# A change to a kernel

A Trainium2 kernel in raw Bass. Each change is traced through the code before it is run; then its result is given, and at the end why.

## The inputs

From the reference program:

~~~python
kernel_name = 'mk_conv_attn_hybrid_d2_conv_nchw768_r4_b6fe8a'
~~~

The reference program's inputs, by name, type and shape:

~~~text
x: float32 [4, 192, 16, 16]
L0_conv_w1: float32 [2, 8, 24, 24]
L0_conv_b1: float32 [2, 8, 24]
L0_conv_w2: float32 [2, 8, 24, 24]
L0_conv_b2: float32 [2, 8, 24]
L1_attn_w_qkv: float32 [192, 576]
L1_attn_b_qkv: float32 [576]
L1_attn_w_proj: float32 [192, 192]
L1_attn_b_proj: float32 [192]
L1_ffn_w_gate: float32 [192, 16]
L1_ffn_expert_bias: float32 [16]
L1_ffn_wg: float32 [16, 192, 384]
L1_ffn_wu: float32 [16, 192, 384]
L1_ffn_wd: float32 [16, 384, 192]
L1_ffn_swg: float32 [192, 384]
L1_ffn_swu: float32 [192, 384]
L1_ffn_swd: float32 [384, 192]
~~~

## The kernel

This version passes the check below. Parts that the changes do not touch are left out, as marked.

~~~python
from contextlib import ExitStack
import numpy as np
import concourse.bass as bass
from concourse import mybir
F32 = mybir.dt.float32
BF16 = mybir.dt.bfloat16
F16 = mybir.dt.float16
F32R = mybir.dt.float32r
I32 = mybir.dt.int32
U32 = mybir.dt.uint32
ALU = mybir.AluOpType
ACT = mybir.ActivationFunctionType
AX = mybir.AxisListType
B, C, H, W = 4, 192, 16, 16
N = H * W
TOK = B * N
NT = TOK // 128
CH = C // 2
WF = W // 2 + 1
MODES = H * WF
MA = 80
MB = MODES - MA
BLK = 24
GC = 2 * BLK
GROUPS = C // GC
IM = 64
LAMBDA = 0.01
HEADS, HD = 12, 16
HPT = HEADS // 2
SCALE = HD ** -0.5
E, TOPK, FF = 16, 2, 384
FC = FF // 128
TILE = 128
TILES = (TOK * TOPK + E * (TILE - 1)) // TILE
SURE = TOK * TOPK // TILE
PAIRS = (TILES - 1) // 2
assert SURE % 2 == 0 and TILES % 2 == 1
SLOTS = TILES * TILE
GU = 2 * 2 * FF
DN = FC * C
EXTRA = 13200
SPLIT = 2 * 2 * 2 * TILE + 3 * 2 * 2 * FF
LATE = 14
EPS = 1e-5
HALVES = (range(0, NT // 2), range(NT // 2, NT))
NORM_PARTS = (range(0, NT - 2), range(NT - 2, NT))
WQ = 4 * 128 + C
BIAS_SET = 5
MEMBER_STEP = 5 + 2 * NT + 3
def constants():
# ... lines 51 to 63 left out
    f = np.concatenate([
# ... lines 65 to 67 left out
        np.tile(np.arange(128), (128, 1)),
        p[:, None] + 128 * np.repeat(np.arange(NT), TOPK)[None, :],
        masks,
        np.tile(128 * np.arange(32), (128, 1)),
    ], 1).astype(np.float32)
    before = (p[:, None] < p[None, :]) * 1.0
# ... lines 74 to 76 left out
F_FWD = 0
F_INV = F_FWD + 2 * 2 * MODES
F_IDENT = F_INV + 3 * N
F_IOTA = F_IDENT + 128
F_TOKEN = F_IOTA + 128
F_MASK = F_TOKEN + NT * TOPK
F_TILE0 = F_MASK + HPT
F_ALL = F_TILE0 + 32
def program(nc, a, out):
    ctx = ExitStack()
    with ctx:
        def sb(name, shape, dt=F32):
            return ctx.enter_context(nc.sbuf_tensor(name, shape, dt))
        def sem(name):
            return ctx.enter_context(nc.semaphore(name))
        xhat_rows = nc.dram_tensor("xhat_rows", [TOK, C], F32).ap()
        slot_rows = nc.dram_tensor("slot_rows", [SLOTS, C], F32).ap()
# ... lines 94 to 96 left out
        ident = table(F_IDENT, F_IOTA)
# ... lines 98 to 101 left out
        before, ones, upto = cb[:, 0:128], cb[:, 128:256], cb[0:E, 256:256 + E]
# ... lines 103 to 105 left out
        tok = sb("tok", [128, NT, C])
        tok_b = sb("tok_b", [128, NT, C])
        with nc.sbuf_tensor("rounded", [128, E * GU + EXTRA], F32R) as rounded:
            pass
        with nc.sbuf_tensor("before_split", [128, E * GU + EXTRA - SPLIT], F32), nc.sbuf_tensor("split", [128, SPLIT], F32R) as split:
            pass
        main = sb("main", [128, E * GU + EXTRA])
        at = [(E - LATE) * GU]
        def carve(cols, start=None):
            at[0] = (at[0] if start is None else start) + cols
            assert at[0] <= E * GU + EXTRA, at[0]
            return main[:, at[0] - cols:at[0]]
        def carve_r(cols):
            carve(cols)
            return rounded[:, at[0] - cols:at[0]]
# ... lines 121 to 142 left out
        assert at[0] >= spectral_end
        negmax = carve(2 * 2 * (CH + HPT)).rearrange("p (t q f) -> p t q f", t=2, q=2)
        v_sb = carve(2 * 2 * HEADS * 32).rearrange("p (s k h d) -> p s k h d", s=2, k=2, h=HEADS)
        probs_flat = carve(2 * 8 * N)
        assert at[0] <= E * GU
        carve(0, after_xT)
        probs = probs_flat.rearrange("p (s k h n) -> p s k h n", s=2, k=2, h=4)
        o_sb = carve(2 * 3 * N).rearrange("p (s j n) -> p s j n", s=2, j=3)
        xhat = probs_flat[:, 0:NT * C].rearrange("p (t c) -> p t c", t=NT)
        recip = carve(2 * N).rearrange("p (s n) -> p s n", s=2)
        den = recip
        stats = carve(NT * 6).rearrange("p (t s) -> p t s", t=NT)
        meanvar = carve(NT * 2).rearrange("p (t s) -> p t s", t=NT)
        std = carve(NT)
        rstd = carve(NT)
        eps_col = sb("eps_col", [128, 1])[:, :]
        warm = sb("warm", [128, 1])[:, :]
        ended_act = sb("ended_act", [128, 1])[:, :]
        ended_dve = sb("ended_dve", [128, 1])[:, :]
        wqkv_raw = carve(2 * WQ).rearrange("p (k n) -> p k n", k=2)
        wqkv = [carve_r(2 * WQ).rearrange("p (k n) -> p k n", k=2) for _ in range(2)]
        wproj = carve(3 * C).rearrange("p (j n) -> p j n", j=3)
        bproj = carve(C)
        x2T = carve(B * 2 * N, E * GU).rearrange("p (b k n) -> p b k n", b=B, k=2)
        xhat2 = carve(NT * C).rearrange("p (t c) -> p t c", t=NT)
        assert at[0] <= after_xT
        carve(0, after_xT)
        hid_s = carve(FC * 512).rearrange("p (f n) -> p f n", f=FC)
        silu_s = [carve(512) for _ in range(2)]
        weight = carve(NT * TOPK).rearrange("p (t k) -> p t k", t=NT)
        slot_i = carve(NT * TOPK).bitcast(I32)
# ... lines 174 to 206 left out
        xgT = [split[:, i * 512:(i + 1) * 512].rearrange("p (s k n) -> p s k n", s=2, k=2) for i in range(2)]
        w_gate = [split[:, 1024 + i * 4 * FF:1024 + (i + 1) * 4 * FF].rearrange("p (s k f) -> p s k f", s=2, k=2) for i in range(2)]
        w_up = [split[:, 1024 + (8 + 2 * i) * FF:1024 + (10 + 2 * i) * FF].rearrange("p (k f) -> p k f", k=2) for i in range(2)]
        y_back = carve(NT * TOPK * C, 0).rearrange("p (t k c) -> p t k c", t=NT, k=TOPK)
        out_T = carve(B * 2 * N).rearrange("p (b k n) -> p b k n", b=B, k=2)
        gu_e = lambda e: main[0:CH, bass.ds(e * GU, GU)].rearrange("p (k f) -> p k f", k=2)
        gate_or_up_e = lambda e, m: gu_e(e)[:, :, m * FF:(m + 1) * FF]
        dn_e = lambda e: down_all[:, bass.ds(e * DN, DN)].rearrange("p (k c) -> p k c", k=FC)
        bank = [ctx.enter_context(nc.psum_tensor(f"bank{i}", [128, 512], F32)) for i in range(8)]
        names = """ld_fwd ld_const ld_w1 ld_w2 ld_res ld_attn ld_qkv ld_shared ld_experts ld_late
        zeroed w_zeroed w_split bias_zeroed eps_set negated
        spec_done spec_act spec_dve hid_done hid_ready y_done y_clipped y_ready img_done img_ready
        tok_done tok_ready tok_b_ready stats_ready mv_ready std_ready rstd_ready xhat_ready
        xT_done xT_high xT_low qk_done v_done q_high q_low k_high k_low k_masked_pool k_masked_dve v_ready smax_done smax_ready rT_done qmax_ready
        st_done exp_ready pv_done recip_ready den_ready norm_ready proj_done attn_ready
        stats2 mv2 std2 rstd2 xhat2_ready xhat2_stored x2T_done x2T_ready
        logits_done exp_logit_ready route rank_done count_done base_done end_done inv_done
        padded_ready ended_ready is_part_ready is_tile_ready id_tile_ready expert_ready used_ready loop_act loop_dve rows_zeroed slot_token_ready
        sg_done su_done silu_s_ready hid_s_ready shared_done shared_ready
        xg_done xgT_high xgT_low w_gate_high w_gate_low w_up_high w_up_low gate_done up_done silu_ready hidden_ready hT_done hT_ready down_done y_out_ready
        mixed half_mixed outT_done outT_ready stored""".split()
        S = {n: sem(n) for n in names}
        ld_pix = [sem(f"ld_pix{b}") for b in range(B)]
        gathered = [sem(f"gathered{p}") for p in range(2)]
        y_stored = [sem(f"y_stored{p}") for p in range(2)]
        back = [sem(f"back{i}") for i in range(NT)]
        block = ctx.enter_context(nc.Block())
        def one_head_keys(engine, b, part, t):
            return engine.tensor_tensor(k_sb[part][:, b % 2, t], k_all[part][:, t, :].bitcast(F32).unsqueeze(1).broadcast_to([128, HPT, N]),
                                        mask.unsqueeze(2).broadcast_to([128, HPT, N]), ALU.mult)
        def loop_pairs(engine, step, skipped=None):
# ... lines 238 to 240 left out
            used = engine.value_load(used_i[0:1, 0:1], min_val=SURE, max_val=TILES)
            with engine.Fori(SURE // 2, PAIRS - 1) as i:
                with engine.If(used > 2 * i):
                    step(2 * i, 0, i)
                    step(2 * i + 1, 1, i)
                if skipped:
                    with engine.Else():
                        skipped(False)
            with engine.If(used > 2 * (PAIRS - 1)):
                for t in range(2 * (PAIRS - 1), TILES):
                    step(t, t % 2, t // 2)
            if skipped:
                with engine.Else():
                    skipped(True)
        def shared_banks(u):
            return ((0, 2), (1, 3), (6, 7))[u % FC]
        def max_bank(n):
            return bank[2 + n % 3 if n < 12 else n % 2][:, :]
        def max_units(b, u):
            upto = lambda v: max(0, min(12, -(-12 * (v - 3) // 7)))
            return range(upto(u), upto(u + 1)) if b + 1 < B else range(0)
        def spectrum_units():
            for pair in range(2):
                for b in range(2 * pair, 2 * pair + 2):
                    yield bank[(3 * pair + b % 2) % 4][0:MA, 0:2 * C], y_low[0:MA, b].rearrange("p q r c -> p (q r c)")
                yield bank[(3 * pair + 2) % 4][:, 0:2 * C], y_high[:, 2 * pair:2 * pair + 2, :].rearrange("p b c -> p (b c)")
        def load_pixels(queue, b):
            queue.dma_start(pix[:, b, 0:2 * C].rearrange("p (k c) -> p k c", k=2),
                            a["x"][b].rearrange("c h w -> (c h w)").rearrange("(k p c) -> p k c", k=2, p=128)).then_inc(ld_pix[b], 16)
        def load_blocks(queue, dst, src, sem):
            for k in range(2):
                i, o = slice(BLK * k, BLK * k + BLK), slice(BLK * k, BLK * k + BLK)
                im = slice(IM + BLK * k, IM + BLK * k + BLK)
                block_k = src.rearrange("r (q k) i o -> k r i q o", k=2)[k]
                for r in range(2):
                    queue.dma_start(dst[i, :, r, o], block_k[r]).then_inc(sem, 16)
                    queue.dma_start(dst[im, :, 1 - r, o], block_k[r]).then_inc(sem, 16)
        @block.sync
        def _(sp):
# ... lines 280 to 308 left out
            sp.dma_start(shared_dn[:, :].rearrange("p (k c) -> p k c", k=FC),
                         a["swd"].rearrange("(k p) c -> p k c", k=FC)).then_inc(S["ld_shared"], 16)
            for e in range(E - LATE):
                sp.dma_start(gu_e(e)[:, :, 0:FF], a["wg"][e].rearrange("(k p) f -> p k f", k=2)).then_inc(S["ld_experts"], 16)
                sp.dma_start(gu_e(e)[:, :, FF:], a["wu"][e].rearrange("(k p) f -> p k f", k=2)).then_inc(S["ld_experts"], 16)
            for e in range(E):
                sp.dma_start(dn_e(e), a["wd"][e].rearrange("(k p) c -> p k c", k=FC)).then_inc(S["ld_experts"], 16)
            sp.wait_ge(S["w_zeroed"], 5)
            for t in range(SURE, TILES, 2):
# ... lines 318 to 327 left out
            def store(t, p):
                sp.wait_ge(S["y_out_ready"], t + 1)
                sp.dma_start(slot_rows[bass.ds(t * TILE, TILE), :], y_out[:, p, :]).then_inc(y_stored[p], 16)
            def skipped(last):
                sp.sem_inc(y_stored[0], 32 if last else 16)
                sp.sem_inc(y_stored[1], 16)
# ... lines 334 to 343 left out
        def _(pool):
            nc.gpsimd.memset(w1, 0.0).then_inc(S["zeroed"], 1)
            nc.gpsimd.memset(b1, 0.0).then_inc(S["zeroed"], 1)
            nc.gpsimd.memset(w2, 0.0).then_inc(S["zeroed"], 1)
            nc.gpsimd.memset(pix[:, :, 2 * C:], 0.0).then_inc(S["zeroed"], 1)
            pool.wait_ge(S["zeroed"], 4)
            nc.gpsimd.memset(b1[32:IM, :], 1.0).then_inc(S["zeroed"], 1)
            pool.wait_ge(S["zeroed"], 5)
            nc.gpsimd.memset(wqkv_raw, 0.0).then_inc(S["w_zeroed"], 1)
            nc.gpsimd.memset(wproj, 0.0).then_inc(S["w_zeroed"], 1)
            nc.gpsimd.memset(wgate[:, :, :], 0.0).then_inc(S["w_zeroed"], 1)
            pool.wait_ge(S["w_zeroed"], 3)
            nc.gpsimd.memset(wqkv_raw[CH:CH + 1, 1, 256:512].rearrange("p (t n) -> p t n", t=2)[:, :, CH:CH + HPT], 1.0).then_inc(S["w_zeroed"], 1)
            pool.wait_ge(S["w_zeroed"], 4)
            nc.gpsimd.memset(shared_gu[CH:, :], 0.0).then_inc(S["w_zeroed"], 1)
            pool.wait_ge(S["w_zeroed"], 5)
            for i, (part, value) in enumerate(((xT[0][CH:, :, :, :], 0.0), (xT[0][CH:CH + 1, :, 1, :], 1.0), (xT[1][CH:, :, :, :], 0.0),
                                               (v_sb, 1.0), (negmax, 0.0))):
                nc.gpsimd.memset(part.bitcast(F32), value).then_inc(S["bias_zeroed"], 1)
                pool.wait_ge(S["bias_zeroed"], i + 1)
            pool.wait_ge(S["tok_ready"], B)
            pool.wait_ge(S["ld_attn"], 8 * 16)
            nc.gpsimd.tensor_tensor(tok_b[:, :, :], tok[:, :, :],
                                    bproj[:, :].unsqueeze(1).broadcast_to([128, NT, C]), ALU.add).then_inc(S["tok_b_ready"], 1)
            for b in range(B):
                if b >= 2:
                    pool.wait_ge(S["st_done"], 12 * (b - 1))
                for part, t in ((0, 0), (1, 0), (1, 1)):
                    pool.wait_ge(S["k_high"] if part == 0 else S["k_low"], b + 1)
                    one_head_keys(nc.gpsimd, b, part, t).then_inc(S["k_masked_pool"], 1)
            pool.wait_ge(S["v_done"], B)
            pool.wait_ge(S["k_masked_pool"], 3 * B)
            nc.gpsimd.memset(x2T[CH:, :, :, :], 0.0).then_inc(S["bias_zeroed"], 1)
            pool.wait_ge(S["bias_zeroed"], BIAS_SET + 1)
            nc.gpsimd.memset(x2T[CH:CH + 1, :, 1, :], 1.0).then_inc(S["bias_zeroed"], 1)
            for t in range(NT):
                pool.wait_ge(S["xhat2_ready"], t + 1)
                pool.dma_start(xhat_rows[128 * t:128 * t + 128, :], xhat2[:, t, :]).then_inc(S["xhat2_stored"], 16)
            pool.wait_ge(S["is_tile_ready"], 1)
            nc.gpsimd.tensor_tensor(id_tile, is_tile, token_id.unsqueeze(2).broadcast_to([128, NT * TOPK, 32]), ALU.mult).then_inc(S["id_tile_ready"], 1)
            pool.wait_ge(S["xhat2_stored"], 16 * NT)
            pool.wait_ge(S["slot_token_ready"], 1)
            def gather(t):
                if t >= 2:
                    pool.wait_ge(S["xg_done"], t - 1)
                pool.indirect_dma_start(xg[:, t % 2, :], None, xhat_rows,
                                        bass.IndirectOffsetOnAxis(ap=slot_token[:, t:t + 1], axis=0)).then_inc(gathered[t % 2], 16)
            for t in range(SURE + 2):
                gather(t)
            pool.wait_ge(S["expert_ready"], 2)
            used = pool.value_load(used_i[0:1, 0:1], min_val=SURE, max_val=TILES)
            for t in range(SURE + 2, TILES, 2):
                with pool.If(used > t - 2):
                    for tt in range(t, min(t + 2, TILES)):
                        gather(tt)
            pool.wait_ge(y_stored[0], 16 * ((TILES + 1) // 2))
            pool.wait_ge(y_stored[1], 16 * (TILES // 2))
            for t in range(NT):
                for k in range(TOPK):
# ... lines 403 to 406 left out
        def _(act):
# ... lines 408 to 414 left out
            for b in range(B):
                act.wait_ge(S["spec_done"], 2 * b + 1)
                act.activation(spec[:, 0:2, b * MODES:(b + 1) * MODES],
                               bank[2 * b % 4][:, 0:2 * MODES].rearrange("p (q m) -> p q m", q=2), ACT.Copy).then_inc(S["spec_act"], 1)
            act.wait_ge(S["ld_w1"], 10 * 16)
            for v in range(2 * GROUPS):
                bp, q = v // GROUPS, v % GROUPS
                act.wait_ge(S["hid_done"], v + 1)
                act.activation(hid[:, q, bp * 2 * MODES:(bp + 1) * 2 * MODES],
                               bank[4 + v % 4][:, 0:2 * MODES], ACT.Relu, bias=b1[:, q:q + 1]).then_inc(S["hid_ready"], 1)
            act.wait_ge(S["eps_set"], 1)
            act.activation(warm, eps_col, ACT.Sqrt)
            def token_major(s):
                pair, h = s // 2, s % 2
                act.wait_ge(S["tok_done"], s + 1)
                dst = tok[:, 4 * pair + h:4 * pair + h + 3:2, :].rearrange("p b (g i) -> p b g i", i=3)
                src = bank[s][:, 0:3 * 128].rearrange("p (i b g) -> p b g i", i=3, b=2)
                act.activation(dst, src, ACT.Copy).then_inc(S["tok_ready"], 1)
            def deviations(tiles, mv, std_sem):
                act.wait_ge(S[mv], tiles.stop)
                act.activation(std[:, tiles.start:tiles.stop], meanvar[:, tiles.start:tiles.stop, 1], ACT.Sqrt, bias=eps_col).then_inc(S[std_sem], 1)
            def xT_high(b):
                act.wait_ge(S["xT_done"], b + 1)
                act.activation(xT[0][0:CH, b, :, :], bank[4 + b][0:CH, :].rearrange("p (k n) -> p k n", k=2), ACT.Copy).then_inc(S["xT_high"], 1)
            def high_parts(b):
                act.wait_ge(S["qk_done"], b + 1)
                if b >= 1:
                    act.wait_ge(S["k_masked_pool"], 3 * b)
                    act.wait_ge(S["k_masked_dve"], b)
                act.activation(k_all[0], bank[1][:, :].rearrange("p (t n) -> p t n", t=2), ACT.Copy).then_inc(S["k_high"], 1)
                if b >= 2:
                    act.wait_ge(S["st_done"], 12 * (b - 1))
                act.activation(q_sb[0][:, b % 2], bank[0][:, :].rearrange("p (t n) -> p t n", t=2), ACT.Copy).then_inc(S["q_high"], 1)
            def values(b):
                if b == 0:
                    act.wait_ge(S["bias_zeroed"], BIAS_SET)
                act.wait_ge(S["v_done"], b + 1)
                if b >= 2:
                    act.wait_ge(S["pv_done"], 3 * (b - 1))
                act.activation(v_sb[:, b % 2, :, :, 0:HD],
                               bank[5][:, 0:2 * C].rearrange("p (k h d) -> p k h d", k=2, d=HD), ACT.Copy).then_inc(S["v_ready"], 1)
            def tokens_for_experts(b):
                act.wait_ge(S["x2T_done"], b + 1)
                act.activation(x2T[0:CH, b, :, :], bank[b % 2][0:CH, :].rearrange("p (k n) -> p k n", k=2), ACT.Copy).then_inc(S["x2T_ready"], 1)
            def shared_silu(u):
                act.wait_ge(S["sg_done"], u + 1)
                if u >= 2:
                    act.wait_ge(S["hid_s_ready"], u - 1)
                act.activation(silu_s[u % 2], bank[shared_banks(u)[0]][:, :], ACT.Silu).then_inc(S["silu_s_ready"], 1)
            for s in range(2):
                token_major(s)
            deviations(HALVES[0], "mv_ready", "std_ready")
            for b in range(2):
                xT_high(b)
            for s in range(2, 4):
                token_major(s)
            deviations(HALVES[1], "mv_ready", "std_ready")
            high_parts(0)
            values(0)
            for b in range(2, B):
                xT_high(b)
            act.activation(warm, eps_col, ACT.Exp)
            for b in range(B):
                if b + 1 < B:
                    high_parts(b + 1)
                    values(b + 1)
                for j in range(3):
                    quad = 3 * b + j
                    if quad >= 2:
                        act.wait_ge(S["pv_done"], quad - 1)
                    for u in range(4):
                        n = 4 * quad + u
                        act.wait_ge(S["st_done"], n + 1)
                        act.activation(probs[:, quad % 2, u // 2, 2 * (u % 2):2 * (u % 2) + 2, :],
                                       bank[2 + n % 3][:, :].rearrange("p (h n) -> p h n", h=2), ACT.Exp).then_inc(S["exp_ready"], 1)
            deviations(NORM_PARTS[0], "mv2", "std2")
            for b in range(B - 1):
                tokens_for_experts(b)
            deviations(NORM_PARTS[1], "mv2", "std2")
            act.activation(warm, eps_col, ACT.Exp)
            tokens_for_experts(B - 1)
            act.wait_ge(S["route"], 2)
            act.activation(prob, logit, ACT.Exp).then_inc(S["exp_logit_ready"], 1)
            for u in range(FC):
                shared_silu(u)
            def columns_high(t, p):
                act.wait_ge(S["xg_done"], t + 1)
                if not (isinstance(t, int) and t < 2):
                    act.wait_ge(S["up_done"], t - 1)
                act.activation(xgT[0][0:CH, p], bank[5][0:CH, 0:256].rearrange("p (k n) -> p k n", k=2), ACT.Copy).then_inc(S["xgT_high"], 1)
            def expert(t):
                return act.value_load(expert_i[0:1, bass.ds(t, 1)], min_val=0, max_val=E - 1)
            def gate_weights_high(t, p, e):
                if not (isinstance(t, int) and t < 2):
                    act.wait_ge(S["gate_done"], t - 1)
                act.activation(w_gate[0][0:CH, p], gate_or_up_e(e, 0), ACT.Copy).then_inc(S["w_gate_high"], 1)
            def up_weights_high(t, e):
                if not (isinstance(t, int) and t < 1):
                    act.wait_ge(S["up_done"], t)
                act.activation(w_up[0][0:CH], gate_or_up_e(e, 1), ACT.Copy).then_inc(S["w_up_high"], 1)
            def gate(t, p):
                act.wait_ge(S["gate_done"], t + 1)
                if not (isinstance(t, int) and t < 2):
                    act.wait_ge(S["hidden_ready"], t - 1)
                act.activation(silu[:, p, :], bank[p][:, 0:FF], ACT.Silu).then_inc(S["silu_ready"], 1)
            def hidden_columns(t):
                act.wait_ge(S["hT_done"], t + 1)
                if not (isinstance(t, int) and t < 1):
                    act.wait_ge(S["down_done"], t)
                act.activation(hiddenT, bank[4][:, 0:FF], ACT.Copy).then_inc(S["hT_ready"], 1)
            def step(t, p):
                ahead = not (isinstance(t, int) and t + 2 >= TILES)
                if ahead:
                    e = expert(t + 2)
                    gate_weights_high(t + 2, p, e)
                if not (isinstance(t, int) and t + 1 >= TILES):
                    gate(t + 1, 1 - p)
                hidden_columns(t)
                if ahead:
                    columns_high(t + 2, p)
                    up_weights_high(t + 2, e)
# ... lines 536 to 549 left out
            loop_pairs(act, lambda t, p, half: step(t, p))
            act.activation(ended_act, eps_col, ACT.Copy).then_inc(S["loop_act"], 1)
            for u in range(FC, 2 * FC):
                shared_silu(u)
            for b in range(B):
                act.wait_ge(S["outT_done"], b + 1)
                act.activation(out_T[0:CH, b, :, :], bank[b][0:CH, :].rearrange("p (k n) -> p k n", k=2), ACT.Copy).then_inc(S["outT_ready"], 1)
        @block.vector
        def _(dve):
            vec = nc.vector
            vec.memset(eps_col, EPS).then_inc(S["eps_set"], 1)
            for b in range(B):
# ... lines 562 to 564 left out
                if b == 1:
                    for w, loaded, count in ((w1, "ld_w1", 10), (w2, "ld_w2", 9)):
                        dve.wait_ge(S[loaded], 16 * count)
                        vec.tensor_scalar(w[IM:, :, 0, :], w[IM:, :, 0, :], -1.0, None, ALU.mult).then_inc(S["negated"], 1)
            dve.wait_ge(S["ld_qkv"], 8 * 16)
            for cols, scale in ((slice(0, 256), SCALE), (slice(256, WQ), 1.0)):
                vec.tensor_scalar(wqkv[0][:, :, cols], wqkv_raw[:, :, cols], scale, None, ALU.mult).then_inc(S["w_split"], 1)
            dve.wait_ge(S["w_split"], 2)
            for cols, scale in ((slice(0, 256), SCALE), (slice(256, WQ), 1.0)):
                vec.scalar_tensor_tensor(wqkv[1][:, :, cols], wqkv_raw[:, :, cols], scale, wqkv[0][:, :, cols].bitcast(F32),
                                         ALU.mult, ALU.subtract).then_inc(S["w_split"], 1)
            for u, (v, dst) in enumerate(spectrum_units()):
                dve.wait_ge(S["y_done"], u + 1)
# ... lines 578 to 582 left out
            def add_input(z):
                pair, jj = z // 2, z % 2
                dve.wait_ge(S["img_done"], z + 1)
                vec.tensor_tensor(img[:, pair, 384 * jj:384 * jj + 384], bank[4 + z][:, 0:384],
                                  x_res[:, pair, 384 * jj:384 * jj + 384], ALU.add).then_inc(S["img_ready"], 1)
            def statistics(tiles, sem_stats, sem_mv, ready):
                for t in tiles:
                    ready(t)
                    vec.bn_stats(stats[:, t, :], tok[:, t, :]).then_inc(S[sem_stats], 1)
                for t in tiles:
                    dve.wait_ge(S[sem_stats], t + 1)
                    vec.bn_aggr(meanvar[:, t, :], stats[:, t, :]).then_inc(S[sem_mv], 1)
            def normal(tiles, dst, part, sem_std, sem_rstd, sem_out):
                dve.wait_ge(S[sem_std], part + 1)
                vec.reciprocal(rstd[:, tiles.start:tiles.stop], std[:, tiles.start:tiles.stop]).then_inc(S[sem_rstd], 1)
                dve.wait_ge(S[sem_rstd], part + 1)
                for t in tiles:
                    vec.tensor_scalar(dst[:, t, :], tok[:, t, :], meanvar[:, t, 0:1], rstd[:, t:t + 1],
                                      ALU.subtract, ALU.mult).then_inc(S[sem_out], 1)
            def xT_low(b):
                dve.wait_ge(S["xT_high"], b + 1)
                vec.tensor_tensor(xT[1][0:CH, b, :, :], bank[4 + b][0:CH, :].rearrange("p (k n) -> p k n", k=2),
                                  xT[0][0:CH, b, :, :].bitcast(F32), ALU.subtract).then_inc(S["xT_low"], 1)
            def low_parts(b):
                dve.wait_ge(S["k_high"], b + 1)
                if b >= 1:
                    dve.wait_ge(S["k_masked_pool"], 3 * b)
                vec.tensor_tensor(k_all[1], bank[1][:, :].rearrange("p (t n) -> p t n", t=2), k_all[0].bitcast(F32), ALU.subtract).then_inc(S["k_low"], 1)
                if b >= 2:
                    dve.wait_ge(S["st_done"], 12 * (b - 1))
                one_head_keys(vec, b, 0, 1).then_inc(S["k_masked_dve"], 1)
                dve.wait_ge(S["q_high"], b + 1)
                vec.tensor_tensor(q_sb[1][:, b % 2], bank[0][:, :].rearrange("p (t n) -> p t n", t=2), q_sb[0][:, b % 2].bitcast(F32),
                                  ALU.subtract).then_inc(S["q_low"], 1)
            def maxima(b, units):
                for u in units:
                    n, qh, g6 = 12 * b + u, u // 6, u % 6
                    if b >= 1 and u == 0:
                        dve.wait_ge(S["rT_done"], b)
                    dve.wait_ge(S["smax_done"], n + 1)
                    col = CH + 2 * g6 % HPT
                    vec.tensor_reduce(negmax[:, g6 // 3, qh, col:col + 2], max_bank(n).rearrange("p (h n) -> p h n", h=2),
                                      AX.X, ALU.max, negate=True).then_inc(S["smax_ready"], 1)
            def maxima_to_queries(b):
                dve.wait_ge(S["rT_done"], b + 1)
                dve.wait_ge(S["q_high"], b + 1)
                vec.tensor_copy(q_sb[0][CH:CH + HPT, b % 2], bank[5][CH:CH + HPT, :].rearrange("p (t n) -> p t n", t=2)).then_inc(S["qmax_ready"], 1)
            def normalise(quad):
                b, j, s = quad // 3, quad % 3, quad % 2
                dve.wait_ge(S["pv_done"], quad + 1)
                vec.reciprocal(recip[:, s], bank[6 + s][:, 0:N]).then_inc(S["recip_ready"], 1)
                dve.wait_ge(S["recip_ready"], quad + 1)
                vec.stream_shuffle(den[:, s], recip[:, s], [HD + i % HD for i in range(32)]).then_inc(S["den_ready"], 1)
                dve.wait_ge(S["den_ready"], quad + 1)
                if b >= 2 and j == 0:
                    dve.wait_ge(S["proj_done"], b - 1)
                vec.tensor_tensor(o_sb[:, b % 2, j], bank[6 + s][:, 0:N], den[:, s], ALU.mult).then_inc(S["norm_ready"], 1)
            def add_attention(b):
                dve.wait_ge(S["proj_done"], b + 1)
                if b == 0:
                    dve.wait_ge(S["tok_b_ready"], 1)
                vec.tensor_tensor(tok[:, 2 * b:2 * b + 2, :], tok_b[:, 2 * b:2 * b + 2, :],
                                  bank[5][:, 0:2 * C].rearrange("p (h c) -> p h c", h=2), ALU.add).then_inc(S["attn_ready"], 1)
# ... lines 646 to 656 left out
                xT_low(b)
            maxima(0, range(12))
            for b in range(B):
                maxima_to_queries(b)
                if b:
                    normalise(3 * b - 1)
                if b + 1 < B:
                    low_parts(b + 1)
                for u in range(12):
                    maxima(b + 1, max_units(b, u))
                    if b and u == 2:
                        add_attention(b - 1)
                        if b == B - 1:
                            statistics(NORM_PARTS[0], "stats2", "mv2", lambda t: dve.wait_ge(S["attn_ready"], t // 2 + 1))
                    if u == 11 and b == B - 1:
                        normal(NORM_PARTS[0], xhat2, 0, "std2", "rstd2", "xhat2_ready")
                    if u in (8, 11):
                        normalise(3 * b + (u == 11))
            normalise(3 * B - 1)
            add_attention(B - 1)
            statistics(NORM_PARTS[1], "stats2", "mv2", lambda t: dve.wait_ge(S["attn_ready"], t // 2 + 1))
            normal(NORM_PARTS[1], xhat2, 1, "std2", "rstd2", "xhat2_ready")
            def shared_hidden(u):
                dve.wait_ge(S["silu_s_ready"], u + 1)
                dve.wait_ge(S["su_done"], u + 1)
                if u == FC:
                    dve.wait_ge(S["shared_done"], 2)
                vec.tensor_tensor(hid_s[:, u % FC, :], silu_s[u % 2], bank[shared_banks(u)[1]][:, :], ALU.mult).then_inc(S["hid_s_ready"], 1)
            def shared_rows(u):
                dve.wait_ge(S["shared_done"], u + 1)
                vec.tensor_tensor(tok_b[:, 2 * u:2 * u + 2, :], tok[:, 2 * u:2 * u + 2, :],
                                  bank[7 - u % 2][:, 0:2 * C].rearrange("p (h c) -> p h c", h=2), ALU.add).then_inc(S["shared_ready"], 1)
            steps = [0]
            def step(instruction):
                steps[0] += 1
                instruction.then_inc(S["route"], 1)
                dve.wait_ge(S["route"], steps[0])
            def per_tile(x, n=E):
                return x.unsqueeze(2).broadcast_to([128, NT, n])
            def put(instruction):
                steps[0] += 1
                instruction.then_inc(S["route"], 1)
# ... lines 699 to 705 left out
            step(vec.tensor_tensor(prob, prob, per_tile(small[:, 2, :]), ALU.mult))
            for t in range(NT):
                put(vec.max(top[:, t, :], prob[:, t, :]))
            for t in range(NT):
                dve.wait_ge(S["route"], steps[0] - NT + 1)
                put(vec.max_index(top_i[:, t, :], top[:, t, :], prob[:, t, :]))
            dve.wait_ge(S["route"], steps[0])
            step(vec.tensor_copy(top_f, top_i[:, :, 0:TOPK]))
            step(vec.tensor_tensor(chosen, iota[:, 0:E].unsqueeze(1).unsqueeze(1).broadcast_to([128, NT, TOPK, E]),
                                   top_f.unsqueeze(3).broadcast_to([128, NT, TOPK, E]), ALU.is_equal))
            step(vec.tensor_tensor(member, chosen[:, :, 0, :], chosen[:, :, 1, :], ALU.add))
            assert steps[0] == MEMBER_STEP
            step(vec.reduce_sum(small[:, 1, :], top[:, :, 0:TOPK], AX.X))
            step(vec.reciprocal(small[:, 2, :], small[:, 1, :]))
            put(vec.tensor_tensor(weight, top[:, :, 0:TOPK], per_tile(small[:, 2, :], TOPK), ALU.mult))
            dve.wait_ge(S["count_done"], 1)
            step(vec.tensor_scalar(count_i[0:E, :], bank[4][0:E, 256:384], float(TILE - 1), None, ALU.add))
            step(vec.tensor_scalar(padded_i[0:E, :], count_i[0:E, :], -TILE, None, ALU.bitwise_and))
            vec.tensor_copy(padded[0:E, :], padded_i[0:E, :]).then_inc(S["padded_ready"], 1)
            shared_hidden(0)
            dve.wait_ge(S["base_done"], 1)
            step(vec.tensor_tensor(at_slot, chosen, bank[5][:, 0:NT * E].rearrange("p (t e) -> p t e", t=NT)
                                   .unsqueeze(2).broadcast_to([128, NT, TOPK, E]), ALU.mult))
            step(vec.reduce_sum(slot_f.rearrange("p (t k) -> p t k", t=NT), at_slot, AX.X))
            step(vec.tensor_copy(slot_i, slot_f))
            step(vec.tensor_scalar(part_i, slot_i, TILE - 1, None, ALU.bitwise_and))
            step(vec.tensor_scalar(tile_i, slot_i, 7, None, ALU.logical_shift_right))
            step(vec.tensor_copy(part_f, part_i))
            step(vec.tensor_copy(tile_f, tile_i))
            dve.wait_ge(S["end_done"], 1)
            vec.tensor_tensor(ended[0:E, :], bank[4][0:E, 384:416], tile_start, ALU.is_le).then_inc(S["ended_ready"], 1)
            pairs = NT * TOPK
            vec.tensor_tensor(is_tile, iota[:, 0:32].unsqueeze(1).broadcast_to([128, pairs, 32]),
                              tile_f.unsqueeze(2).broadcast_to([128, pairs, 32]), ALU.is_equal).then_inc(S["is_tile_ready"], 1)
            vec.tensor_tensor(is_part, iota.unsqueeze(1).broadcast_to([128, pairs, 128]),
# ... lines 741 to 751 left out
            def hidden_rows(t, p):
                dve.wait_ge(S["silu_ready"], t + 1)
                dve.wait_ge(S["up_done"], t + 1)
                if not (isinstance(t, int) and t < 2):
                    dve.wait_ge(S["hT_done"], t - 1)
                vec.tensor_tensor(hidden[:, p, :], silu[:, p, :], bank[2 + p][:, 0:FF], ALU.mult).then_inc(S["hidden_ready"], 1)
            def down_rows(t, p, half):
                dve.wait_ge(S["down_done"], t + 1)
                if not (isinstance(t, int) and t < 2):
                    dve.wait_ge(y_stored[p], 16 * half)
                vec.tensor_copy(y_out[:, p, :], bank[6][:, 0:C]).then_inc(S["y_out_ready"], 1)
            def expert(t):
                return dve.value_load(expert_i[0:1, bass.ds(t, 1)], min_val=0, max_val=E - 1)
            def gate_weights_low(t, p, e):
                dve.wait_ge(S["w_gate_high"], t + 1)
                vec.tensor_tensor(w_gate[1][0:CH, p], gate_or_up_e(e, 0), w_gate[0][0:CH, p].bitcast(F32), ALU.subtract).then_inc(S["w_gate_low"], 1)
            def up_weights_low(t, e):
                dve.wait_ge(S["w_up_high"], t + 1)
                vec.tensor_tensor(w_up[1][0:CH], gate_or_up_e(e, 1), w_up[0][0:CH].bitcast(F32), ALU.subtract).then_inc(S["w_up_low"], 1)
            def columns_low(t, p):
                dve.wait_ge(S["xgT_high"], t + 1)
                vec.tensor_tensor(xgT[1][0:CH, p], bank[5][0:CH, 0:256].rearrange("p (k n) -> p k n", k=2),
                                  xgT[0][0:CH, p].bitcast(F32), ALU.subtract).then_inc(S["xgT_low"], 1)
            def expert_step(t, p, half):
                ahead = not (isinstance(t, int) and t + 2 >= TILES)
                if ahead:
                    e = expert(t + 2)
                    gate_weights_low(t + 2, p, e)
                    columns_low(t + 2, p)
                if not (isinstance(t, int) and t + 1 >= TILES):
                    hidden_rows(t + 1, 1 - p)
                if ahead:
                    up_weights_low(t + 2, e)
                down_rows(t, p, half)
# ... lines 786 to 803 left out
            def mix(t):
                dve.wait_ge(back[t], 16 * TOPK)
                vec.scalar_tensor_tensor(tok[:, t, :], y_back[:, t, 0, :], weight[:, t, 0:1], tok_b[:, t, :], ALU.mult, ALU.add).then_inc(S["half_mixed"], 1)
                dve.wait_ge(S["half_mixed"], t + 1)
                vec.scalar_tensor_tensor(tok_b[:, t, :], y_back[:, t, 1, :], weight[:, t, 1:2], tok[:, t, :], ALU.mult, ALU.add).then_inc(S["mixed"], 1)
            for u in range(FC, 2 * FC):
                shared_hidden(u)
# ... lines 811 to 819 left out
        def _(pe):
# ... lines 821 to 878 left out
            def token_major(s):
                pair, h = s // 2, s % 2
                pe.wait_ge(S["img_ready"], 2 * (pair + 1))
                if s == 0:
                    pe.wait_ge(S["y_ready"], 6)
                for i in range(3):
                    last = tr(bank[s][:, 128 * i:128 * i + 128], img[:, pair, 256 * i + 128 * h:256 * i + 128 * h + 128], ident)
                last.then_inc(S["tok_done"], 1)
            def xhat_T(b):
                if b == 2:
                    pe.wait_ge(S["img_ready"], 4)
                pe.wait_ge(S["xhat_ready"], 2 * b + 2)
                for k in range(2):
                    for h in range(2):
                        last = tr(bank[4 + b][0:CH, 256 * k + 128 * h:256 * k + 128 * h + 128], xhat[:, 2 * b + h, k * CH:(k + 1) * CH], ident)
                last.then_inc(S["xT_done"], 1)
            def mm3(dst, w, x, first=True, last=True):
                mm(dst, w(0), x(0), start=first, stop=False)
                mm(dst, w(0), x(1), start=False, stop=False)
                return mm(dst, w(1), x(0), start=False, stop=last)
# ... lines 899 to 968 left out
            def attend(quad):
                b, j, s = quad // 3, quad % 3, quad % 2
                pe.wait_ge(S["exp_ready"], 4 * quad + 4)
                if quad >= 2:
                    pe.wait_ge(S["norm_ready"], quad - 1)
                for kh in range(2):
                    for h in range(4):
                        last = mm(bank[6 + s][32 * h:32 * h + 32, 0:N], v_sb[:, b % 2, kh, 4 * j + h, :], probs[:, s, kh, h, :],
                                  start=(kh == 0), stop=(kh == 1))
                last.then_inc(S["pv_done"], 1)
            def project_out(b):
                pe.wait_ge(S["norm_ready"], 3 * b + 3)
                if b + 2 < B:
                    pe.wait_ge(S["v_ready"], b + 3)
                else:
                    pe.wait_ge(S["qmax_ready"], B)
                if b == B - 1:
                    pe.wait_ge(S["attn_ready"], b)
                for h in range(2):
                    for j in range(3):
                        last = mm(bank[5][:, h * C:(h + 1) * C], o_sb[:, b % 2, j, 128 * h:128 * h + 128], wproj[:, j, :],
                                  start=(j == 0), stop=(j == 2))
                last.then_inc(S["proj_done"], 1)
# ... lines 992 to 1024 left out
            def shared_gate_up(u):
                half, f = u // FC, u % FC
                for m in range(2):
                    for b in range(2):
                        for k in range(2):
                            last = mm(bank[shared_banks(u)[m]][:, b * N:(b + 1) * N],
                                      shared_gu[:, k * 2 * FF + m * FF + 128 * f:k * 2 * FF + m * FF + 128 * f + 128],
                                      x2T[:, 2 * half + b, k, :], start=(k == 0), stop=(k == 1))
                    last.then_inc(S["su_done" if m else "sg_done"], 1)
            def shared_down(u):
                for h in range(2):
                    t = 2 * u + h
                    for f in range(FC):
                        last = mm(bank[7 - u % 2][:, h * C:(h + 1) * C], hid_s[:, f, 128 * (t % 4):128 * (t % 4) + 128],
                                  shared_dn[:, f * C:(f + 1) * C], start=(f == 0), stop=(f == FC - 1))
                last.then_inc(S["shared_done"], 1)
            def rank_and_count():
                pe.wait_ge(S["route"], MEMBER_STEP)
                rank = bank[5][:, 0:NT * E].rearrange("p (t e) -> p t e", t=NT)
                for t in range(NT):
                    last = mm(bank[4][0:E, 256:384], member[:, t, :], ones, start=(t == 0), stop=(t == NT - 1))
                last.then_inc(S["count_done"], 1)
                mm(rank, before, member, start=True, stop=False, skip_group_check=True)
                for t in range(NT - 1):
                    mm(rank[:, t + 1:, :], ones, member[:, t:t + 1, :].broadcast_to([128, NT - 1 - t, E]),
                       start=False, stop=False, skip_group_check=True)
            def base():
                pe.wait_ge(S["padded_ready"], 1)
                rank = bank[5][:, 0:NT * E].rearrange("p (t e) -> p t e", t=NT)
                mm(rank, padded[0:E, :], before[0:E, 0:E].unsqueeze(1).broadcast_to([E, NT, E]), start=False, stop=True,
                   skip_group_check=True).then_inc(S["base_done"], 1)
                mm(bank[4][0:E, 384:416], upto, padded[0:E, 0:32], start=True, stop=True).then_inc(S["end_done"], 1)
            def slot_tokens():
                pe.wait_ge(S["ended_ready"], 1)
                mm(bank[4][0:1, 448:480], ones[0:E, 0:1], ended[0:E, :], start=True, stop=True)
                pe.wait_ge(S["is_part_ready"], 1)
                pe.wait_ge(S["id_tile_ready"], 1)
                for s in range(NT * TOPK):
                    last = mm(bank[5][:, 128:160], is_part[:, s, :], id_tile[:, s, :], start=(s == 0), stop=(s == NT * TOPK - 1))
                last.then_inc(S["inv_done"], 1)
            def tokens_for_experts(b):
                pe.wait_ge(S["xhat2_ready"], 2 * b + 2)
                if b >= 2:
                    pe.wait_ge(S["x2T_ready"], b - 1)
                for k in range(2):
                    for h in range(2):
                        last = tr(bank[b % 2][0:CH, 256 * k + 128 * h:256 * k + 128 * h + 128], xhat2[:, 2 * b + h, k * CH:(k + 1) * CH], ident)
                last.then_inc(S["x2T_done"], 1)
            def gate_logits(tiles):
                for t in tiles:
                    for k in range(2):
                        last = mm(bank[4][:, t * E:(t + 1) * E], x2T[:, t // 2, k, 128 * (t % 2):128 * (t % 2) + 128],
                                  wgate[:, k, :], start=(k == 0), stop=(k == 1))
                last.then_inc(S["logits_done"], 1)
            pe.wait_ge(S["w_zeroed"], 5)
            pe.wait_ge(S["ld_shared"], 3 * 16)
            pe.wait_ge(S["ld_attn"], 8 * 16)
            attend(3 * B - 1)
            for b in range(B - 1):
                tokens_for_experts(b)
            pe.wait_ge(S["exp_ready"], 48)
            pe.wait_ge(S["x2T_ready"], B - 1)
            pe.wait_ge(S["bias_zeroed"], BIAS_SET + 2)
            shared_gate_up(0)
            project_out(B - 1)
            gate_logits(NORM_PARTS[0])
            tokens_for_experts(B - 1)
            pe.wait_ge(S["x2T_ready"], B)
            gate_logits(NORM_PARTS[1])
            shared_gate_up(1)
            pe.wait_ge(S["attn_ready"], B)
            rank_and_count()
            pe.wait_ge(S["norm_ready"], 12)
            base()
            shared_gate_up(2)
            slot_tokens()
            pe.wait_ge(S["hid_s_ready"], FC)
            shared_down(0)
            pe.wait_ge(S["ld_experts"], 16 * (2 * (E - LATE) + E))
            pe.wait_ge(S["ld_late"], 16 * 2 * LATE)
            pe.wait_ge(S["expert_ready"], 1)
            pe.wait_ge(S["slot_token_ready"], 1)
            def tokens_T(t, p, half):
                pe.wait_ge(gathered[p], 16 * half + 16)
                if not (isinstance(t, int) and t < 1):
                    pe.wait_ge(S["xgT_low"], t)
                for k in range(2):
                    last = tr(bank[5][0:CH, 128 * k:128 * k + 128], xg[:, p, k * CH:(k + 1) * CH], ident)
                last.then_inc(S["xg_done"], 1)
            def gate_up(t, p, m):
                if m == 0:
                    pe.wait_ge(S["xgT_low"], t + 1)
                pe.wait_ge(S["w_up_low" if m else "w_gate_low"], t + 1)
                if not (isinstance(t, int) and t < 2):
                    pe.wait_ge(S["hidden_ready" if m else "silu_ready"], t - 1)
                w = (lambda i, k: w_up[i][0:CH, k]) if m else (lambda i, k: w_gate[i][0:CH, p, k])
                for k in range(2):
                    last = mm3(bank[2 * m + p][:, 0:FF], lambda i: xgT[i][0:CH, p, k, :], lambda i: w(i, k), k == 0, k == 1)
                last.then_inc(S["up_done" if m else "gate_done"], 1)
            def hidden_T(t, p):
                pe.wait_ge(S["hidden_ready"], t + 1)
                if not (isinstance(t, int) and t < 1):
                    pe.wait_ge(S["hT_ready"], t)
                for f in range(FC):
                    last = tr(bank[4][:, 128 * f:128 * f + 128], hidden[:, p, 128 * f:128 * f + 128], ident)
                last.then_inc(S["hT_done"], 1)
            def down(t, e):
                pe.wait_ge(S["hT_ready"], t + 1)
                if isinstance(t, int) and t < 1:
                    pe.wait_ge(S["shared_ready"], 2)
                else:
                    pe.wait_ge(S["y_out_ready"], t)
                for f in range(FC):
                    last = mm(bank[6][:, 0:C], hiddenT[:, 128 * f:128 * f + 128], down_all[:, bass.ds(e * DN + f * C, C)],
                              start=(f == 0), stop=(f == FC - 1))
                last.then_inc(S["down_done"], 1)
            def expert(t):
                return pe.value_load(expert_i[0:1, bass.ds(t, 1)], min_val=0, max_val=E - 1)
            def step(t, p, half):
                more = not (isinstance(t, int) and t + 1 >= TILES)
                if more:
                    gate_up(t + 1, 1 - p, 0)
                hidden_T(t, p)
                if not (isinstance(t, int) and t + 2 >= TILES):
                    tokens_T(t + 2, p, half + 1)
                if more:
                    gate_up(t + 1, 1 - p, 1)
                down(t, expert(t))
# ... lines 1153 to 1163 left out
            for u in range(FC, 2 * FC):
                shared_gate_up(u)
            pe.wait_ge(S["hid_s_ready"], 2 * FC)
            shared_down(2)
            shared_down(3)
# ... lines 1169 to 1174 left out
_NAMES = {"x": "x", "w1": "L0_conv_w1", "b1": "L0_conv_b1", "w2": "L0_conv_w2", "b2": "L0_conv_b2",
# ... lines 1176 to 1178 left out
def kernel(**inputs):
    import concourse.bacc as bacc
    from concourse.bass_utils import run_bass_kernel_spmd
    nc = bacc.Bacc("TRN2", target_bir_lowering=False, num_devices=1)
    tables = constants()
    arrays = {k: np.ascontiguousarray(inputs[v]) for k, v in _NAMES.items()}
    arrays.update(tables_f32=tables[0], tables_bf16=tables[1])
    aps = {k: nc.dram_tensor(k, v.shape, mybir.dt.from_np(v.dtype), kind="ExternalInput").ap() for k, v in arrays.items()}
    out = nc.dram_tensor("out", [B, C, H, W], F32, kind="ExternalOutput").ap()
    program(nc, aps, out)
    return run_bass_kernel_spmd(nc, [arrays], core_ids=[0]).results[0]["out"]
~~~

## The check

Each version is built for the chip and then run in the instruction-level simulator with its race detector on. The run must end, and the outputs must be finite and agree with the reference within bounds. A version can fail by a data race, a semaphore race, a deadlock, NaN or inf, wrong values, a read of memory that it has not written, or a refusal by the build. The simulator fills memory that was never written with NaN and refuses most reads of bytes that still belong to an earlier tile.

## Change 1, to the kernel above

~~~diff
--- before.py
+++ after.py
@@ -253,7 +253,9 @@
                 with engine.Else():
                     skipped(True)
         def shared_banks(u):
-            return ((0, 2), (1, 3), (6, 7))[u % FC]
+            return ((1, 3), (0, 2), (6, 7))[u % FC]
+        def x2T_bank(b):
+            return bank[b == 1]
         def max_bank(n):
             return bank[2 + n % 3 if n < 12 else n % 2][:, :]
         def max_units(b, u):
@@ -376,6 +378,10 @@
             nc.gpsimd.memset(x2T[CH:, :, :, :], 0.0).then_inc(S["bias_zeroed"], 1)
             pool.wait_ge(S["bias_zeroed"], BIAS_SET + 1)
             nc.gpsimd.memset(x2T[CH:CH + 1, :, 1, :], 1.0).then_inc(S["bias_zeroed"], 1)
+            pool.wait_ge(S["rstd2"], 1)
+            for t in NORM_PARTS[0]:
+                nc.gpsimd.tensor_scalar(xhat2[:, t, :], tok[:, t, :], meanvar[:, t, 0:1], rstd[:, t:t + 1],
+                                        ALU.subtract, ALU.mult).then_inc(S["xhat2_ready"], 1)
             for t in range(NT):
                 pool.wait_ge(S["xhat2_ready"], t + 1)
                 pool.dma_start(xhat_rows[128 * t:128 * t + 128, :], xhat2[:, t, :]).then_inc(S["xhat2_stored"], 16)
@@ -455,7 +461,7 @@
                                bank[5][:, 0:2 * C].rearrange("p (k h d) -> p k h d", k=2, d=HD), ACT.Copy).then_inc(S["v_ready"], 1)
             def tokens_for_experts(b):
                 act.wait_ge(S["x2T_done"], b + 1)
-                act.activation(x2T[0:CH, b, :, :], bank[b % 2][0:CH, :].rearrange("p (k n) -> p k n", k=2), ACT.Copy).then_inc(S["x2T_ready"], 1)
+                act.activation(x2T[0:CH, b, :, :], x2T_bank(b)[0:CH, :].rearrange("p (k n) -> p k n", k=2), ACT.Copy).then_inc(S["x2T_ready"], 1)
             def shared_silu(u):
                 act.wait_ge(S["sg_done"], u + 1)
                 if u >= 2:
@@ -669,7 +675,9 @@
                         if b == B - 1:
                             statistics(NORM_PARTS[0], "stats2", "mv2", lambda t: dve.wait_ge(S["attn_ready"], t // 2 + 1))
                     if u == 11 and b == B - 1:
-                        normal(NORM_PARTS[0], xhat2, 0, "std2", "rstd2", "xhat2_ready")
+                        tiles = NORM_PARTS[0]
+                        dve.wait_ge(S["std2"], 1)
+                        vec.reciprocal(rstd[:, tiles.start:tiles.stop], std[:, tiles.start:tiles.stop]).then_inc(S["rstd2"], 1)
                     if u in (8, 11):
                         normalise(3 * b + (u == 11))
             normalise(3 * B - 1)
@@ -718,11 +726,11 @@
             step(vec.reduce_sum(small[:, 1, :], top[:, :, 0:TOPK], AX.X))
             step(vec.reciprocal(small[:, 2, :], small[:, 1, :]))
             put(vec.tensor_tensor(weight, top[:, :, 0:TOPK], per_tile(small[:, 2, :], TOPK), ALU.mult))
+            shared_hidden(0)
             dve.wait_ge(S["count_done"], 1)
             step(vec.tensor_scalar(count_i[0:E, :], bank[4][0:E, 256:384], float(TILE - 1), None, ALU.add))
             step(vec.tensor_scalar(padded_i[0:E, :], count_i[0:E, :], -TILE, None, ALU.bitwise_and))
             vec.tensor_copy(padded[0:E, :], padded_i[0:E, :]).then_inc(S["padded_ready"], 1)
-            shared_hidden(0)
             dve.wait_ge(S["base_done"], 1)
             step(vec.tensor_tensor(at_slot, chosen, bank[5][:, 0:NT * E].rearrange("p (t e) -> p t e", t=NT)
                                    .unsqueeze(2).broadcast_to([128, NT, TOPK, E]), ALU.mult))
@@ -1065,10 +1073,10 @@
             def tokens_for_experts(b):
                 pe.wait_ge(S["xhat2_ready"], 2 * b + 2)
                 if b >= 2:
-                    pe.wait_ge(S["x2T_ready"], b - 1)
+                    pe.wait_ge(S["x2T_ready"], 1 if b == 2 else 3)
                 for k in range(2):
                     for h in range(2):
-                        last = tr(bank[b % 2][0:CH, 256 * k + 128 * h:256 * k + 128 * h + 128], xhat2[:, 2 * b + h, k * CH:(k + 1) * CH], ident)
+                        last = tr(x2T_bank(b)[0:CH, 256 * k + 128 * h:256 * k + 128 * h + 128], xhat2[:, 2 * b + h, k * CH:(k + 1) * CH], ident)
                 last.then_inc(S["x2T_done"], 1)
             def gate_logits(tiles):
                 for t in tiles:
@@ -1083,10 +1091,11 @@
             for b in range(B - 1):
                 tokens_for_experts(b)
             pe.wait_ge(S["exp_ready"], 48)
-            pe.wait_ge(S["x2T_ready"], B - 1)
+            pe.wait_ge(S["x2T_ready"], 2)
             pe.wait_ge(S["bias_zeroed"], BIAS_SET + 2)
             shared_gate_up(0)
             project_out(B - 1)
+            pe.wait_ge(S["x2T_ready"], B - 1)
             gate_logits(NORM_PARTS[0])
             tokens_for_experts(B - 1)
             pe.wait_ge(S["x2T_ready"], B)
~~~

### Trace

1. The hunks in order.
- `shared_banks`: unit 0 (and 3) now uses banks (1, 3), unit 1 (and 4) banks (0, 2). New `x2T_bank(b)` gives banks 0, 1, 0, 0 for b = 0..3, where it was 0, 1, 0, 1.
- Pool: after `rstd2 >= 1`, six `tensor_scalar` write `xhat2[:, 0..5]` and increment `xhat2_ready`.
- ACT `tokens_for_experts` reads `x2T_bank(b)`.
- DVE: `normal(NORM_PARTS[0], ...)` is cut to the `std2` wait and the reciprocal; the `rstd2` wait and six writes go.
- DVE: `shared_hidden(0)` moves ahead of the `count_done` wait.
- PE `tokens_for_experts`: `x2T_ready` wait is 1 for b = 2, 3 for b = 3; it writes `x2T_bank(b)`.
- PE: the wait before `shared_gate_up(0)` drops from 3 to 2; the wait for 3 moves before `gate_logits(NORM_PARTS[0])`.

2. Pool operands. `xhat2`, `tok`, `meanvar` and `rstd` are all SBUF, fp32, 128 partitions, so no PSUM operand reaches GpSimd. Are the reads ordered? `rstd2 >= 1` comes from the reciprocal that writes `rstd[:, 0:6]`. That reciprocal waits `std2 >= 1`, which ACT raises after `mv2 >= 6`; the `bn_aggr`s follow `stats2`, and the `bn_stats` follow `attn_ready` up to 3. So `meanvar[0..5]` and `tok[0..5]` are complete. Later writes of `tok` are tiles 6, 7 (`add_attention(3)`) and `mix`, which follows the Pool's own DMAs. `xhat2` is carved after `x2T`, and Pool has already passed `v_done >= B` and `k_masked_pool >= 12`. The data side closes.

3. `xhat2_ready` now has two producers: Pool gives six increments (tiles 0..5), DVE gives two (tiles 6, 7) in `normal(NORM_PARTS[1], xhat2, 1, ...)`. The waits are PE's `2 * b + 2` = 2, 4, 6, 8 and Pool's `t + 1` = 1..8. Can a DVE increment land before Pool's sixth and help meet the wait for 6? The DVE writes follow `add_attention(3)`, which has `dve.wait_ge(S["proj_done"], b + 1)` = 4, raised by the last matmul of `project_out(B - 1)`. In PE program order that comes after `tokens_for_experts(2)`, which holds `pe.wait_ge(S["xhat2_ready"], 6)`. Until PE passes that wait, no DVE increment can exist, so the value 6 is reached by Pool's six alone. Waits 7 and 8 are then met by DVE's tiles 6 and 7. The waits at 2 and 4 are met by Pool increments attached to its own instructions, as are the store waits 1..6. The count totals 8, matching `xhat2_stored >= 16 * NT`.

4. Does the move close a cycle? Pool needs `rstd2 >= 1`, raised at b = 3, u = 11, before `normalise(10)`. DVE gets there after `normalise(9)` (`pv_done >= 10`) and `std2 >= 1`. ACT raises `std2` after all 48 exps, which need `st_done` 48 from PE before `attend(11)`. The reciprocal stands at the same point as before. Pool's preceding memsets need `v_done` and `k_masked_pool`. PE's wait `bias_zeroed >= 7` is met before the new Pool block. No new cycle.

5. `rstd2` in `normal(part 1)`: the wait is `>= 2`; increments are the new reciprocal and the second, total 2. The removed `rstd2 >= 1` wait guarded only the removed writes. `std[:, 6:8]` and `rstd[:, 6:8]` are disjoint from what Pool reads.

6. Banks of the transposes.
- b = 0 writes bank 0, b = 1 bank 1, as before.
- b = 2 writes bank 0 after `x2T_ready >= 1`, ACT's copy of b = 0; the old `b - 1` was also 1.
- b = 3 writes bank 0 after `x2T_ready >= 3`, ACT's copy of b = 2 out of bank 0.
ACT reads b = 3 after `x2T_done >= 4`. Each overwrite has its reader's semaphore before it.

7. `shared_gate_up(0)` writes banks 1 and 3 and reads `x2T[:, 0]`, `x2T[:, 1]` (half = 0). `x2T_ready >= 2` covers both copies, and the second copy is the last reader of bank 1. Bank 3 was read by the exps (`bank[2 + n % 3]`), covered by `exp_ready >= 48`. ACT's copy of b = 2 may still be reading bank 0, which these matmuls do not touch; the following `project_out(3)` writes bank 5. `gate_logits` for tiles 0..5 reads `x2T[:, 0..2]`, hence the moved wait for 3, which precedes it.

8. Is unit 0's result overwritten before use? Bank 1 is read by `shared_silu(0)` and bank 3 by `shared_hidden(0)`. With b = 3 now on bank 0, no printed PE line before the expert stage writes bank 1 or 3. `shared_gate_up(1)` writes banks 0 and 2 after `x2T_ready >= B`, ACT's copy of b = 3 out of bank 0; bank 2's readers were the exps. Unit 2 stays on 6, 7. Before the expert `gate_up` reuses banks 0..3, PE waits `hid_s_ready >= FC`, which covers the three hidden products and, through `silu_s_ready`, the three silus.

9. Moved `shared_hidden(0)`. It waits `silu_s_ready >= 1` and `su_done >= 1`. ACT issues `shared_silu(0)` after the logit exp, needing `sg_done >= 1`, which PE raised long before; none depends on `count_done` or `padded_ready`. It writes `hid_s[:, 0]`, carved at `after_xT`, over `o_sb`. The last reader of `o_sb` is `project_out(3)`, whose `proj_done >= 4` DVE has awaited; its last writer `normalise(11)` is covered through `norm_ready >= 12` in that projection. It reads bank 3 while PE's `rank_and_count` writes banks 4 and 5: different banks. The preceding `put` writes `weight`, carved after `silu_s`, disjoint; `route` counting is unchanged, since `shared_hidden` increments `hid_s_ready` only.

10. Units 3, 4, 5 after the loop now go to (1, 3), (0, 2), (6, 7). In the loop, bank p holds the gate and bank 2 + p the up product. A tile's reads of both are ordered before its own `down`, through `silu_ready`, `hidden_ready` and `hT_done`. The waits between the loop and `shared_gate_up(3)` (lines 1153 to 1163) and the final `outT` writes are left out. In the printed lines, `hid_s_ready >= 2 * FC` precedes `shared_down(2)` and covers all six reads of these banks.

11. Weighing. No printed line leaves an access unordered, and no cycle forms. The riskiest new item is `xhat2_ready` shared by Pool and DVE; it is closed by `pe.wait_ge(S["xhat2_ready"], 2 * b + 2)` at b = 2 standing before `project_out(B - 1)`, whose `proj_done` gates DVE's increments. Next is the b = 3 transpose into bank 0, closed by the `x2T_ready` wait for 3. A semaphore race report on the shared counter remains the likeliest failure, but the forecast is a pass.

Verdict before the run: it passes the check (chance of passing: 77 in 100).

### Result

The version failed with a data race.

~~~text
RaceCondition: Serialization hazard (Pool instruction with Q7 core 0 writing SBUF partitions 96-111 then Pool instruction with Q7 core 6 writing SBUF partitions 96-111): the earlier instruction is Pool instruction #35 and engine Pool is only synchronized with Pool instructions through #34 when the current instruction issues; two Q7 cores both reading, or both writing, the same 16 SBUF partitions at the same time can corrupt data and hang the Pool engine (seen on trn2 hardware). Make the Pool engine wait for the earlier instruction's completion before it issues the current one.
Earlier instruction:
I-308 :  PL Memset wait:S[bias_zeroed]>=6 out=[dt.float32@main_set+3651328:[[37776, 1], [512, 4], [1, 256]]] mode=Const constant=1065353216  update:S[bias_zeroed]++1
Current instruction:
I-310 :  PL TensorScalarPtr wait:S[rstd2]>=1 out=[dt.float32@main_set+26624:[[37776, 128], [1, 192]]] in=[dt.float32@tok_set:[[1536, 128], [1, 192]], dt.float32@main_set+30768:[[37776, 128], [1, 1]], dt.float32@main_set+30792:[[37776, 128], [1, 1]]] op0=AluOpType.subtract reverse0=False op1=AluOpType.mult reverse1=False apply_transpose=False is_tensor_scalar_addr=False is_scalar_tensor_tensor=False is_tensor_tensor_scan=False negate_second_output=False  update:S[xhat2_ready]++1
~~~

## Trying a fix

The earlier instruction, I-308, is the memset of `x2T[CH:CH + 1, :, 1, :]`. CH is 96 and Pool cores are counted from the operand's start partition, so core 0 serves partitions 96-111. The current one, I-310, is the change's first `tensor_scalar` on `xhat2[:, t, :]`; it starts at partition 0, so core 6 serves 96-111. Pool has waited for `bias_zeroed` 6, instruction #34, but not for I-308's own increment to 7 (#35). `rstd2` comes from DVE and does not order I-308. Pool itself must wait for `BIAS_SET + 2`, 5 + 2 = 7, before the loop; PE's wait for 7 is on another engine. The six new writes and the later `id_tile` product all start at partition 0, and the earlier partial memsets already have waits, so no other printed place needs one.

~~~diff
--- before.py
+++ after.py
@@ -379,4 +379,5 @@
             pool.wait_ge(S["bias_zeroed"], BIAS_SET + 1)
             nc.gpsimd.memset(x2T[CH:CH + 1, :, 1, :], 1.0).then_inc(S["bias_zeroed"], 1)
+            pool.wait_ge(S["bias_zeroed"], BIAS_SET + 2)
             pool.wait_ge(S["rstd2"], 1)
             for t in NORM_PARTS[0]:
~~~

The memsets raise `bias_zeroed` to exactly 7 before the new wait, so it can be met and it orders I-308 before all six Pool writes. It adds no cycle and no space. What remains is a fault hidden behind this one, such as `xhat2_ready` shared by Pool and DVE; DVE's two increments follow PE's wait for 6 through `proj_done`. Left-out lines around the moved banks leave a smaller risk, so a pass is likely. Chance of passing: 86 in 100.

The patched version passed the check.

The pass confirms that the missing order was Pool's own wait for count 7 of `bias_zeroed`; no chip ran the patched version. The line cures the fault and gives up no part of the change, only an overlap of the last one-partition memset with the first `tensor_scalar`. The same wait would also serve directly behind `pool.wait_ge(S["rstd2"], 1)`, before the loop. The forecast's concern over `xhat2_ready` did not materialise.

## Why change 1 failed

The Trainium skill, "GPSIMD Engine Reference", says consecutive Pool instructions are no barrier between Q7 cores. The race message adds that two cores must not both read, or both write, the same 16 partitions at once; here the two writes fall on disjoint columns and it is still reported. Before the change the next Pool compute instruction waited for `is_tile_ready`, which follows `end_done`, raised after PE's wait for `BIAS_SET + 2`. The message says that this can corrupt data and hang the Pool engine, as seen on trn2; no chip ran this version.

The trace in hindsight. Step 2 checked the new Pool instructions by their operands alone and ended "The data side closes." It never looked at the neighbour on the same engine, the one-partition memset just above. The printed code showed the gap: every earlier Pool memset that starts above partition 0 is followed by a `pool.wait_ge` on its own count, and the new block had no wait for `BIAS_SET + 2`.

Step 4's "PE's wait `bias_zeroed >= 7` is met before the new Pool block" is false. PE reaches that wait only after `tokens_for_experts(2)`, which needs all six Pool increments, and Pool issues the memset before the block without waiting for its completion. Step 11's "No printed line leaves an access unordered" falls with it.

The risk ranked first, two producers of `xhat2_ready`, remains in the patched version, and the check accepted it. Step 3, on that count, and steps 6 to 8, on the banks, hold.

To carry over. When a Pool compute instruction is added behind an earlier one, compare the start partitions of their operands. Where different starts make different cores both read, or both write, the same 16 partitions, check that Pool has waited, directly or through a chain, for the earlier one's completion, even if the bytes are disjoint.
